# A change to a kernel

A Trainium2 kernel in raw Bass. Each change is traced through the code before it is run; then its result is given, and at the end why.

## The inputs

From the reference program:

~~~python
kernel_name = 'mk_xattn_ffn_d2_seqx_r8_5345d4'
~~~

The reference program's inputs, by name, type and shape:

~~~text
x: float32 [128, 64, 128]
ctx_1024: float32 [128, 64, 128]
L0_xattn_wq: float32 [128, 128]
L0_xattn_wk: float32 [128, 128]
L0_xattn_wv: float32 [128, 128]
L0_xattn_wo: float32 [128, 128]
L0_ffn_w1: float32 [512, 128]
L0_ffn_b1: float32 [512]
L0_ffn_w2: float32 [128, 512]
L0_ffn_b2: float32 [128]
L1_xattn_ln1_g: float32 [128]
L1_xattn_ln1_b: float32 [128]
L1_xattn_ln2_g: float32 [128]
L1_xattn_ln2_b: float32 [128]
L1_xattn_Wq: float32 [128, 1024]
L1_xattn_Wkv: float32 [128, 2048]
L1_xattn_Wo: float32 [1024, 128]
L1_ffn_Wg: float32 [128, 8]
L1_ffn_bg: float32 [8]
L1_ffn_W1: float32 [8, 128, 512]
L1_ffn_b1: float32 [8, 512]
L1_ffn_W2: float32 [8, 512, 128]
L1_ffn_b2: float32 [8, 128]
~~~

## The kernel

This version passes the check below. Parts that the changes do not touch are left out, as marked.

~~~python
import numpy as np
import concourse.bass as bass
from concourse import mybir
# ... lines 4 to 9 stand in the diff
ACT = mybir.ActivationFunctionType
AX = mybir.AxisListType
P = 128
BATCH, SEQ, D = 128, 64, 128
TILES = BATCH * SEQ // P
GT = 4
GROUPS = TILES // GT
NSEQ = 2 * GT
FF = 512
KB = FF // P
HEADS1 = 16
EXPERTS = 8
TOP = 4
EPS = 1e-5
ROUND = 12582912.0
# ... lines 25 to 52 left out
def rep(ap, axis, n):
    shape = list(ap.shape)
    return ap.unsqueeze(axis).broadcast_to(shape[:axis] + [n] + shape[axis:])
def known(*values):
    return all(isinstance(v, int) for v in values)
def walk(eng, first, last, unroll, lo, hi, step):
    for n in range(first, lo):
        step(n // unroll, n % unroll)
    with eng.Fori(lo // unroll, hi // unroll) as i:
        for k in range(unroll):
            step(i, k)
    for n in range(hi, last):
        step(n // unroll, n % unroll)
# ... lines 66 to 71 stand in the diff
    sem = s.sem
    w_const, w_l0, w_bit, w_attn, w_moe = [sem(n) for n in ("w_const", "w_l0", "w_bit", "w_attn", "w_moe")]
    s.w_moe = w_moe
    bit_abs, bit_sum, bit_q, bit_t, bit_tc = [sem(n) for n in ("bit_abs", "bit_sum", "bit_q", "bit_t", "bit_tc")]
    pr_t, pr_tc, pr_m, pr_mc = [sem(n) for n in ("prep_transposed", "prep_copied", "prep_fused", "prep_stored")]
    b1_t = sem("moe_b1_transposed")
    with ExitStack() as ctx:
        sb = lambda name, shape, dt=F32: ctx.enter_context(nc.sbuf_tensor(name, shape, dt))
        w1 = sb("w1_raw", [P, KB, D])
        w2 = sb("w2_raw", [P, FF])
        wt = sb("w_scaled", [P, 2, FF])
        wb = sb("w_ternary", [P, 2, FF], BF16)
# ... lines 84 to 87 left out
        wo = sb("Wo_raw", [P, 8, D])
# ... lines 89 to 93 left out
        def _(sp):
            sp.dma_start(s.const[:], dram["const"]).then_inc(w_const, 16)
            sp.dma_start(w1[:], dram["L0_ffn_w1"].rearrange("(k p) d -> p k d", p=P)).then_inc(w_bit, 16)
            sp.dma_start(w2[:], dram["L0_ffn_w2"]).then_inc(w_bit, 16)
# ... lines 98 to 101 left out
            for n, name in enumerate(("wq", "wk", "wv", "wo")):
                src = dram["L0_xattn_" + name].rearrange("i (a b e) -> i a b e", b=2, e=8)
                to = s.w_l0[:, n, :]
                if name == "wv":
                    for par in range(2):
                        sp.dma_start(to[:, 64 * par:64 * par + 64].rearrange("i (a e) -> i a e", e=8), src[:, :, par, :]).then_inc(w_l0, 16)
# ... lines 108 to 117 left out
            sp.dma_start(s.moe_wg[:], dram["L1_ffn_Wg"]).then_inc(w_moe, 16)
            sp.dma_start(s.moe_b2[:], dram["L1_ffn_b2"]).then_inc(w_moe, 16)
            for e in range(EXPERTS):
                sp.dma_start(s.moe_w1[:, e, :], dram["L1_ffn_W1"][e, :, :]).then_inc(w_moe, 16)
                sp.dma_start(s.moe_w2[:, e, :, :], dram["L1_ffn_W2"][e, :, :].rearrange("(k p) d -> p k d", p=P)).then_inc(w_moe, 16)
            sp.wait_ge(w_l0, 16 * 16)
        @block.gpsimd
        def _(pool):
# ... lines 126 to 130 left out
        def _(dve):
# ... lines 132 to 135 left out
            dve.tensor_reduce(absum[:, 1:2], w2[:], AX.X, ALU.add, apply_absolute_value=True).then_inc(bit_abs, 1)
# ... lines 137 to 150 left out
            dve.tensor_copy(s.bit_w2[:].rearrange("p k d -> p (k d)"), t1[:, FF:2 * FF]).then_inc(bit_tc, 1)
# ... lines 152 to 156 left out
            for n in range(8):
# ... lines 158 to 160 left out
                if n < 4:
                    dve.tensor_scalar(s.qk[:, heads, :], src, 0.125, None, ALU.mult).then_inc(pr_mc, 1)
# ... lines 163 to 165 left out
        def _(pe):
# ... lines 167 to 170 left out
            for n in range(2):
                for k in range(KB):
                    at = FF * n + P * k
# ... lines 174 to 178 left out
            for n in range(6):
                src = wq[:] if n < 2 else wkv[:]
                at = 512 * (n if n < 2 else n - 2)
# ... lines 182 to 196 left out
def autocorrelation(nc, s, x_in, ctx_in):
# ... lines 198 to 203 left out
    with ExitStack() as ctx:
        sb = lambda name, shape, dt=F32: ctx.enter_context(nc.sbuf_tensor(name, shape, dt))
        cs = [sb(f"a_ctx{n}", [P, GT, D]) for n in range(2)]
        xn = [sb(f"a_xn{n}", [P, GT, D]) for n in range(2)]
# ... lines 208 to 217 left out
        rstd = sb("a_rstd", [P, GT])
# ... lines 219 to 233 left out
        def _(sp):
            def step(i, k):
                g = 2 * i + k
                if not (known(i) and i == 0):
                    sp.wait_ge(x_loaded[k], 16 * i)
                    sp.wait_ge(m["ct"], g - 1)
                sp.dma_start(s.xg(g), xv[:, bass.ts(g, GT), :]).then_inc(x_loaded[k], 16)
                sp.dma_start(cs[k][0:64, :, :], cv[1, :, bass.ts(g, GT), :]).then_inc(c_loaded[k], 16)
                sp.dma_start(cs[k][64:128, :, :], cv[0, :, bass.ts(g, GT), :]).then_inc(c_loaded[k], 16)
            walk(sp, 0, GROUPS, 2, 2, GROUPS, step)
        @block.gpsimd
        def _(pool):
            def norm(g):
                wait(pool, m["stats"], g + 1)
                pool.tensor_tensor(rstd[:], mv[:, :, 1], s.eps[:, 0:GT], ALU.add)
                pool.drain()
                pool.tensor_tensor(rstd[:], rstd[:], s.mhalf[:, 0:GT], ALU.pow).then_inc(m["rstd"], 1)
            def step(i, k):
                g = 2 * i + k
                if not (known(i) and g + 1 >= GROUPS):
                    norm(g + 1)
                pool.wait_ge(m["weights"], g + 1)
                wait(pool, m["rows"], g - 1)
                pool.tensor_tensor(mix[k][:].rearrange("p b (h e) -> p b h e", e=8), rep(wts[:], 2, 16),
                                   rep(s.headmask.rearrange("p (h e) -> p h e", e=8), 1, NSEQ), ALU.mult).then_inc(m["mix"], 1)
# ... lines 259 to 261 left out
        def _(dve):
            def prepare(i, k):
                g = 2 * i + k
                dve.wait_ge(x_loaded[k], 16 * (i + 1))
                for j in range(GT):
                    dve.bn_stats(bst[:, j, :], s.xg(g)[:, j, :])
                dve.drain()
                for j in range(GT):
                    last = dve.bn_aggr(mv[:, j, :], bst[:, j, :])
                last.then_inc(m["stats"], 1)
                dve.wait_ge(m["rstd"], g + 1)
                wait(dve, m["spec"], 4 * (g - 1))
                for j in range(GT):
                    last = dve.tensor_scalar(xn[k][:, j, :], s.xg(g)[:, j, :], mv[:, j, 0:1], rstd[:, j:j + 1], ALU.subtract, ALU.mult)
                last.then_inc(m["xn"], 1)
            def add_out(g):
                dve.drain()
                dve.wait_ge(m["out"], g + 1)
                dve.tensor_tensor(s.xg(g), s.xg(g), OUT[:].rearrange("p (j d) -> p j d", j=GT), ALU.add).then_inc(m["x1"], 1)
            def step(i, k):
                g = 2 * i + k
                if not (known(i) and g >= GROUPS):
                    for h in range(2):
# ... lines 285 to 287 left out
                        dve.tensor_tensor(prod[k][:, 4 * h:4 * h + 4, :], QQ[:].rearrange("p (b c) -> p b c", b=4), kk[h][:],
                                          ALU.mult).then_inc(m["prod"], 1)
# ... lines 290 to 299 left out
                    dve.tensor_tensor(ev[:], v8[:, :, 0:TOP], v8[:, :, 0:1].broadcast_to([P, NSEQ, TOP]), ALU.subtract).then_inc(m["ev"], 1)
# ... lines 301 to 306 left out
                    dve.wait_ge(m["exp"], g + 1)
# ... lines 308 to 317 left out
                    dve.tensor_reduce(wts[:].rearrange("p b e -> p (b e)"), hit[:], AX.X, ALU.add).then_inc(m["weights"], 1)
# ... lines 319 to 323 left out
        def _(act):
            def step(i, k):
                g = 2 * i + k
                new, old = not (known(i) and g >= GROUPS), not (known(i) and g == 0)
                if new:
                    wait(act, m["qk"], 2 * (g - 1))
                    for j in range(GT):
                        act.wait_ge(m["spec"], 4 * g + j + 1)
                        act.activation(spec[k][:, j, :, :], SP_B[j % 2][:].rearrange("p (a c) -> p a c", a=4), ACT.Copy).then_inc(m["spec_copied"], 1)
                if old:
                    act.wait_ge(m["ct"], g)
                    wait(act, m["vt"], g - 1)
                    act.activation(ct[:], CV[:], ACT.Copy).then_inc(m["ct_copied"], 1)
                for h in range(2):
                    if new:
                        act.wait_ge(m["qk"], 2 * g + h + 1)
                        wait(act, m["prod"], 2 * g + h - 1)
                        act.activation(kk[h][:], KK[:].rearrange("p (b c) -> p b c", b=4), ACT.Copy).then_inc(m["kk_copied"], 1)
                    if old and h == 0:
                        act.wait_ge(m["vt"], g)
                        wait(act, m["mixed"], g - 1)
                        act.activation(vt[:], CV[:], ACT.Copy).then_inc(m["vt_copied"], 1)
                        act.wait_ge(m["rows"], g)
                        act.activation(rows_sb[:].rearrange("p b r -> p (b r)"), MIX[:], ACT.Copy).then_inc(m["rows_copied"], 1)
                if old:
                    act.wait_ge(m["mixed"], g)
                    wait(act, m["out"], g - 1)
                    act.activation(mixed[:].rearrange("p b r -> p (b r)"), MIX[:], ACT.Copy).then_inc(m["mixed_copied"], 1)
                if new:
                    act.wait_ge(m["ev"], g + 1)
                    wait(act, m["weights"], g)
                    act.activation(ew[:], ev[:], ACT.Exp).then_inc(m["exp"], 1)
            walk(act, 0, GROUPS + 1, 2, 2, GROUPS - 2, step)
        @block.tensor
        def _(pe):
            wq, wk, wv, wo = (s.w_l0[:, n, :] for n in range(4))
            def step(i, k):
                g = 2 * i + k
                new, old = not (known(i) and g >= GROUPS), not (known(i) and g == 0)
                if new:
                    pe.wait_ge(m["xn"], g + 1)
# ... lines 365 to 394 left out
                if old:
# ... lines 396 to 398 left out
                    for j in range(GT):
                        for u in range(2):
                            at, b = P * j + 64 * (1 - u), 2 * j + u
# ... lines 402 to 417 left out
            walk(pe, 0, GROUPS + 1, 2, 2, GROUPS - 2, step)
def bit_ffn(nc, s):
    sem = s.sem
    names = ("mv r1 amax scale q qt qt_copied h hb gelu sq amax2 scale2 q2 q2t q2t_copied product x2 xb2")
    m = {n: sem("b_" + n) for n in names.split()}
    with ExitStack() as ctx:
        sb = lambda name, shape, dt=F32: ctx.enter_context(nc.sbuf_tensor(name, shape, dt))
# ... lines 425 to 430 left out
        mx = sb("b_mx", [P, GT])
        qs = sb("b_qs", [P, GT])
        deq = [sb(f"b_deq{n}", [P, GT]) for n in range(2)]
        xc = sb("b_xc", [P, GT, D])
        xr = sb("b_xr", [P, GT, D])
# ... lines 436 to 442 stand in the diff
        tmp2 = sb("b_tmp2", [P, GT])
        mx2 = sb("b_mx2", [P, GT])
        qs2 = sb("b_qs2", [P, GT])
        deq2 = [sb(f"b_deq2{n}", [P, GT]) for n in range(2)]
        q2 = [sb(f"b_q2{n}", [P, GT, FF], BF16) for n in range(2)]
        q2t = [sb(f"b_q2t{n}", [P, KB, P], BF16) for n in range(2)]
        block = ctx.enter_context(nc.Block())
        QT = s.pb[0][:].bitcast(BF16)
        HB = s.pb[1:3]
# ... lines 452 to 454 left out
        def _(pool):
            def first(g, k):
                pool.wait_ge(m["mv"], g + 1)
                pool.tensor_tensor(tmp[:], mv[:, :, 1], s.eps[:, 0:GT], ALU.add)
# ... lines 459 to 461 left out
                pool.tensor_tensor(tmp[:], r1[:], r1[:], ALU.mult)
                pool.drain()
                pool.tensor_tensor(tmp[:], tmp[:], mv[:, :, 1], ALU.mult)
# ... lines 465 to 470 left out
                pool.tensor_tensor(s.xg(g), s.xg(g), rep(s.bit_b2[:], 1, GT), ALU.add).then_inc(m["xb2"], 1)
# ... lines 472 to 479 left out
                pool.tensor_scalar(deq[k][:], deq[k][:], s.bit_ws[:, 0:1], None, ALU.mult).then_inc(m["scale"], 1)
            def second(g, k):
                pool.wait_ge(m["sq"], 4 * g + 4)
                pool.tensor_tensor(tmp2[:], ssq[:], s.eps_ff[:, 0:GT], ALU.add)
                pool.drain()
                pool.tensor_scalar(tmp2[:], tmp2[:], 1.0 / FF, None, ALU.mult)
                pool.drain()
                pool.tensor_tensor(tmp2[:], tmp2[:], s.mhalf[:, 0:GT], ALU.pow)
                pool.drain()
                wait(pool, m["x2"], g - 1)
                pool.wait_ge(m["amax2"], 4 * g + 4)
                pool.tensor_tensor(mx2[:], am2[:], tmp2[:], ALU.mult)
                pool.drain()
                pool.tensor_scalar(mx2[:], mx2[:], 1e-5, None, ALU.max)
                pool.drain()
                pool.tensor_scalar(deq2[k][:], mx2[:], 1.0 / 127.0, None, ALU.mult)
                pool.drain()
                pool.tensor_scalar(deq2[k][:], deq2[k][:], s.bit_ws[:, 1:2], None, ALU.mult).then_inc(m["scale2"], 1)
            def step(i, k):
                g = 2 * i + k
                if not (known(i) and g + 1 >= GROUPS):
                    first(g + 1, (k + 1) % 2)
                second(g, k)
            first(0, 0)
# ... lines 504 to 511 stand in the diff
                for j in range(GT):
                    dve.bn_aggr(mv[:, j, :], bst[:, j, :])
                dve.drain()
# ... lines 515 to 520 stand in the diff
                dve.scalar_tensor_tensor(qs[:], qs[:], 127.0, rr[:], ALU.mult, ALU.mult)
                dve.drain()
                for j in range(GT):
                    dve.tensor_scalar(xr[:, j, :], xc[:, j, :], qs[:, j:j + 1], ROUND, ALU.mult, ALU.add)
                dve.drain()
                wait(dve, m["qt"], g - 1)
                dve.tensor_scalar(qb[k][:], xr[:], ROUND, None, ALU.subtract).then_inc(m["q"], 1)
            def add_out(g, k):
                dve.wait_ge(m["product"], GT * (g + 1))
                dve.wait_ge(m["xb2"], g + 1)
# ... lines 531 to 567 stand in the diff
                g = 2 * i + k
                if not (known(i) and g >= GROUPS):
                    act.wait_ge(m["qt"], g + 1)
                    wait(act, m["h"], 4 * (g - 1))
                    act.activation(qt[k][:], QT[:, 0:GT * P], ACT.Copy).then_inc(m["qt_copied"], 1)
# ... lines 573 to 582 stand in the diff
                        act.wait_ge(m["q2t"], n + 1)
                        wait(act, m["product"], n - 1)
                        act.activation(q2t[j % 2][:], T2[j % 2][:, 0:FF].rearrange("p (k c) -> p k c", k=KB), ACT.Copy).then_inc(m["q2t_copied"], 1)
            walk(act, 0, GROUPS + 1, 2, 2, GROUPS - 2, step)
        @block.tensor
        def _(pe):
            def step(i, k):
                g = 2 * i + k
                if not (known(i) and g >= GROUPS):
                    pe.wait_ge(m["q"], g + 1)
                    wait(pe, m["qt_copied"], g)
                    for j in range(GT):
                        last = pe.transpose(QT[:, P * j:P * j + P], qb[k][:, j, :], s.ident_b[:])
                    last.then_inc(m["qt"], 1)
                    pe.wait_ge(m["qt_copied"], g + 1)
                    for j in range(GT):
                        wait(pe, m["hb"], 4 * g + j - 1)
                        pe.matmul(HB[j % 2][:], qt[k][:, P * j:P * j + P], s.bit_w1[:], start=True, stop=True).then_inc(m["h"], 1)
                if not (known(i) and g == 0):
                    pe.wait_ge(m["q2"], g)
                    wait(pe, m["x2"], g - 1)
                    def product(j):
                        pe.wait_ge(m["q2t_copied"], 4 * (g - 1) + j + 1)
                        for b in range(KB):
                            last = pe.matmul(OUT[:, P * j:P * j + P], q2t[j % 2][:, b, :], s.bit_w2[:, b, :], start=b == 0, stop=b == KB - 1)
                        last.then_inc(m["product"], 1)
                    for j in range(GT):
                        n = 4 * (g - 1) + j
                        wait(pe, m["q2t_copied"], n - 1)
                        for b in range(KB):
                            last = pe.transpose(T2[j % 2][:, P * b:P * b + P], q2[1 - k][:, j, P * b:P * b + P], s.ident_b[:])
                        last.then_inc(m["q2t"], 1)
                        if j:
                            product(j - 1)
                    product(GT - 1)
            walk(pe, 0, GROUPS + 1, 2, 2, GROUPS - 2, step)
def cross_attention(nc, s, ctx_in):
# ... lines 620 to 624 left out
    with ExitStack() as ctx:
        sb = lambda name, shape, dt=F32: ctx.enter_context(nc.sbuf_tensor(name, shape, dt))
# ... lines 627 to 644 left out
        def number(i, k, off, limit):
            v = 16 * i + k + off
            return None if known(i) and not 0 <= v < limit else (v, (k + off) % 16)
# ... lines 648 to 654 left out
        def _(sp):
            def step(i, k):
                t = 4 * i + k
                if not (known(i) and i == 0):
                    sp.wait_ge(m["kvn"], t - 3)
                sp.dma_start(cs[k][0:64, :], cvw[1, t, :, :]).then_inc(c_loaded[k], 16)
                sp.dma_start(cs[k][64:128, :], cvw[0, t, :, :]).then_inc(c_loaded[k], 16)
            walk(sp, 0, TILES, 4, 4, TILES, step)
        @block.gpsimd
        def _(pool):
            def step(i, k):
                if n := number(i, k, 1, CHUNKS):
                    v, r = n
                    pool.wait_ge(m["rden"], v + 1)
                    pool.tensor_tensor(pr[r % 4][:], pr[r % 4][:], rep(rden[r % 4][:], 2, P), ALU.mult).then_inc(m["pn"], 1)
                if t := tile(i, k, 9):
                    v, r, _ = t
                    a, b = mv[r % 2], rst[r % 2]
                    pool.wait_ge(m["stats"], v + 1)
                    pool.tensor_tensor(b[:], a[:, :, 1], s.eps[:, 0:2], ALU.add)
                    pool.drain()
                    pool.tensor_tensor(b[:], b[:], s.mhalf[:, 0:2], ALU.pow)
                    pool.drain()
                    pool.tensor_tensor(tmp[:], b[:, 0:1], b[:, 0:1], ALU.mult)
                    pool.drain()
                    pool.tensor_tensor(tmp[:], tmp[:], a[:, 0, 1:2], ALU.mult)
                    pool.drain()
                    pool.tensor_scalar(tmp[:], tmp[:], EPS, None, ALU.add)
                    pool.drain()
                    pool.tensor_tensor(tmp[:], tmp[:], s.mhalf[:, 0:1], ALU.pow)
                    pool.drain()
                    pool.tensor_tensor(b[:, 0:1], b[:, 0:1], tmp[:], ALU.mult).then_inc(m["rstd"], 1)
                if t := tile(i, k, 8):
                    v, r, _ = t
                    pool.wait_ge(m["kvn"], v + 1)
                    pool.tensor_tensor(kv[r][:], kv[r][:], s.ln_g[:], ALU.mult)
                    pool.drain()
                    pool.tensor_tensor(kv[r][:], kv[r][:], s.ln_b[:], ALU.add).then_inc(m["kv"], 1)
            walk(pool, FIRST, LAST, 16, LO, HI, step)
        @block.vector
        def _(dve):
            def step(i, k):
                if n := number(i, k, 1, CHUNKS):
                    v, r = n
                    dve.wait_ge(m["exp"], v + 1)
                    dve.reciprocal(rden[r % 4][:], den[r % 4][:]).then_inc(m["rden"], 1)
# ... lines 701 to 708 left out
                if n := number(i, k, 2, CHUNKS):
                    v, r = n
                    dve.wait_ge(m["s"], v + 1)
                    dve.tensor_reduce(nmax[r % 4][:], SB[r % 2][:].rearrange("p (h c) -> p h c", h=4), AX.X, ALU.max, negate=True).then_inc(m["max"], 1)
# ... lines 713 to 720 left out
                if t := tile(i, k, 9):
# ... lines 722 to 727 left out
                    dve.bn_aggr(mv[r % 2][:, 1, :], bst[:, 1, :]).then_inc(m["stats"], 1)
                if t := tile(i, k, 8):
                    v, r, g = t
                    a, b = mv[r % 2], rst[r % 2]
                    dve.wait_ge(m["rstd"], v + 1)
# ... lines 733 to 738 left out
                if t := tile(i, k, -6):
                    v, r, g = t
                    dve.wait_ge(m["w"], v + 1)
                    dve.tensor_tensor(s.xg(g)[:, r, :], s.xg(g)[:, r, :], WB[:, 0:P], ALU.add).then_inc(m["x3"], 1)
            walk(dve, FIRST, LAST, 16, LO, HI, step)
        @block.scalar
        def _(act):
            def step(i, k):
                if n := number(i, k, 0, CHUNKS):
                    v, r = n
                    act.wait_ge(m["pt"], v + 1)
                    wait(act, m["o"], v - 1)
                    act.activation(ptc[r % 2][:], PT[:], ACT.Copy).then_inc(m["pt_copied"], 1)
                if n := number(i, k, 2, CHUNKS):
                    v, r = n
                    act.wait_ge(m["max"], v + 1)
                    wait(act, m["pt"], v - 3)
                    for h in range(4):
                        last = act.activation(pr[r % 4][:, h, :], SB[r % 2][:, P * h:P * h + P], ACT.Exp, bias=nmax[r % 4][:, h:h + 1],
                                              accum_out=den[r % 4][:, h:h + 1])
                    last.then_inc(m["exp"], 1)
                if t := tile(i, k, 6):
                    v, r, _ = t
                    act.wait_ge(m["kvt"], v + 1)
                    wait(act, m["s"], 4 * (v - 1))
                    act.activation(kvt[r % 2][:].rearrange("p a c -> p (a c)"), KVB[:, 0:256], ACT.Copy).then_inc(m["kvt_copied"], 1)
            walk(act, FIRST, LAST, 16, LO, HI, step)
        @block.tensor
        def _(pe):
            def step(i, k):
                if t := tile(i, k, 6):
                    v, r, _ = t
# ... lines 771 to 784 left out
                if n := number(i, k, 2, CHUNKS):
# ... lines 786 to 788 left out
                    wait(pe, m["exp"], v - 1)
                    for h in range(4):
                        at = 8 * half + 2 * h
                        last = pe.matmul(SB[r % 2][:, P * h:P * h + P], gs[t][:, b, at:at + 2, :],
                                         kvt[t][:, 2 * b:2 * b + 2, :], start=True, stop=True)
                    last.then_inc(m["s"], 1)
                if n := number(i, k, 0, CHUNKS):
# ... lines 796 to 801 left out
                if t := tile(i, k, -5):
                    v, r, _ = t
# ... lines 804 to 807 left out
                    last.then_inc(m["w"], 1)
                if n := number(i, k, -1, CHUNKS):
                    v, r = n
                    pe.wait_ge(m["pt_copied"], v + 1)
                    wait(pe, m["o_copied"], v)
                    pe.matmul(OB[:], kv[r // 4][:, r // 2 % 2, :], ptc[r % 2][:], start=True, stop=True).then_inc(m["o"], 1)
# ... lines 814 to 820 stand in the diff
        sb = lambda name, shape, dt=F32: ctx.enter_context(nc.sbuf_tensor(name, shape, dt))
        bst = sb("d_bn", [P, GT, 6])
        mv = sb("d_mv", [P, GT, 2])
        rst = sb("d_rstd", [P, GT])
        xn = sb("d_xn", [P, GT, D])
        xt = [sb(f"d_xT{n}", [P, GT * P]) for n in range(2)]
        lg = sb("d_logits", [P, GT, EXPERTS])
        v8 = sb("d_top8", [P, GT, EXPERTS])
        ix = sb("d_idx8", [P, GT, EXPERTS], U32)
        dv = sb("d_dv", [P, GT, EXPERTS])
        ex = sb("d_ex", [P, GT, EXPERTS])
        sm = sb("d_sum", [P, GT])
        gp = sb("d_gates", [P, GT, 2])
# ... lines 834 to 840 stand in the diff
        ov = out.rearrange("(t two) s d -> (two s) t d", two=2)
        def group(i, k, off):
            if (k + off) % 8:
                return None
            v = 2 * i + (k + off) // 8
            return None if known(i) and not 0 <= v < GROUPS else (v, (k + off) // 8 % 2)
        def number(i, k, off):
            v = 16 * i + k + off
            return None if known(i) and not 0 <= v < STEPS else (v, (k + off) % 16)
        FIRST, LO, HI, LAST = -8, 16, 112, STEPS + 2
        @block.sync
        def _(sp):
            with sp.Fori(0, GROUPS) as g:
                sp.wait_ge(m["x4"], EXPERTS * (g + 1))
                sp.dma_start(ov[:, bass.ts(g, GT), :], s.xg(g)).then_inc(m["stored"], 16)
            sp.wait_ge(m["stored"], 16 * GROUPS)
        @block.gpsimd
        def _(pool):
            with pool.Fori(0, GROUPS) as g:
                pool.wait_ge(m["stats"], g + 1)
                pool.tensor_tensor(rst[:], mv[:, :, 1], s.eps[:, 0:GT], ALU.add)
                pool.drain()
                pool.tensor_tensor(rst[:], rst[:], s.mhalf[:, 0:GT], ALU.pow).then_inc(m["rstd"], 1)
# ... lines 864 to 869 stand in the diff
                        dve.bn_stats(bst[:, j, :], s.xg(g)[:, j, :])
                    dve.drain()
                    for j in range(GT):
                        last = dve.bn_aggr(mv[:, j, :], bst[:, j, :])
                    last.then_inc(m["stats"], 1)
                if t := group(i, k, 7):
                    g, _ = t
                    dve.wait_ge(m["rstd"], g + 1)
                    wait(dve, m["xt"], g)
                    for j in range(GT):
                        last = dve.tensor_scalar(xn[:, j, :], s.xg(g)[:, j, :], mv[:, j, 0:1], rst[:, j:j + 1], ALU.subtract, ALU.mult)
                    last.then_inc(m["xn"], 1)
                if t := group(i, k, 4):
                    g, par = t
                    dve.wait_ge(m["logits"], g + 1)
                    dve.tensor_tensor(lg[:], AUX[:, 0:GT * EXPERTS].rearrange("p (j e) -> p j e", j=GT), rep(s.moe_bg[:], 1, GT), ALU.add)
# ... lines 886 to 891 left out
                    dve.tensor_tensor(dv[:], v8[:], v8[:, :, 0:1].broadcast_to([P, GT, EXPERTS]), ALU.subtract).then_inc(m["sorted"], 1)
                    dve.drain()
                    for c in range(2):
                        dve.tensor_tensor(eq[:, c, :, :], rep(s.iota_8, 1, GT), ix[:, :, c:c + 1].broadcast_to([P, GT, EXPERTS]), ALU.is_equal)
                if t := group(i, k, 3):
                    g, par = t
                    dve.wait_ge(m["exp"], g + 1)
                    dve.tensor_reduce(sm[:], ex[:], AX.X, ALU.add)
                    dve.drain()
                    dve.reciprocal(sm[:], sm[:])
                    dve.drain()
                    dve.tensor_tensor(gp[:], ex[:, :, 0:2], rep(sm[:], 2, 2), ALU.mult)
                    dve.drain()
                    dve.tensor_reduce(sm[:], gp[:], AX.X, ALU.add)
                    dve.drain()
                    dve.tensor_scalar(sm[:], sm[:], 1e-8, None, ALU.add)
                    dve.drain()
                    dve.reciprocal(sm[:], sm[:])
                    dve.drain()
                    dve.tensor_tensor(gp[:], gp[:], rep(sm[:], 2, 2), ALU.mult)
                    dve.drain()
                    for c in range(2):
                        dve.tensor_tensor(eq[:, c, :, :], eq[:, c, :, :], gp[:, :, c:c + 1].broadcast_to([P, GT, EXPERTS]), ALU.mult)
                    dve.drain()
                    dve.tensor_tensor(comb[par][:], eq[:, 0, :, :], eq[:, 1, :, :], ALU.add).then_inc(m["comb"], 1)
                if t := group(i, k, 1):
# ... lines 918 to 923 stand in the diff
                    dve.drain()
                    dve.wait_ge(m["y"], v + 1)
                    for j in range(GT):
                        last = dve.scalar_tensor_tensor(s.xg(g)[:, j, :], YB[r % 2][:, P * j:P * j + P], comb[r // 8][:, j, r % 8:r % 8 + 1],
                                                        s.xg(g)[:, j, :], ALU.mult, ALU.add)
                    last.then_inc(m["x4"], 1)
# ... lines 930 to 941 stand in the diff
                    act.activation(ex[:], dv[:], ACT.Exp).then_inc(m["exp"], 1)
                if t := group(i, k, 2):
                    g, _ = t
                    act.wait_ge(m["combt"], g + 1)
# ... lines 946 to 956 stand in the diff
            def step(i, k):
# ... lines 958 to 969 stand in the diff
                    wait(pe, m["xt_copied"], g)
                    for j in range(GT):
                        last = pe.transpose(XTB[:, P * j:P * j + P], xn[:, j, :], s.ident)
                    last.then_inc(m["xt"], 1)
                if t := group(i, k, 5):
                    g, par = t
                    if known(g) and g == 0:
                        pe.wait_ge(s.w_moe, 16 * (2 + 2 * EXPERTS))
                    pe.wait_ge(m["xt_copied"], g + 1)
                    wait(pe, m["b2"], g)
                    for j in range(GT):
                        last = pe.matmul(AUX[:, EXPERTS * j:EXPERTS * j + EXPERTS], xt[par][:, P * j:P * j + P], s.moe_wg[:], start=True, stop=True)
                    last.then_inc(m["logits"], 1)
                if t := group(i, k, 2):
                    g, par = t
                    pe.wait_ge(m["comb"], g + 1)
                    for j in range(GT):
                        last = pe.transpose(AUX[0:EXPERTS, P * j:P * j + P], comb[par][:, j, :], s.ident)
                    last.then_inc(m["combt"], 1)
                if t := group(i, k, 1):
                    g, par = t
                    pe.wait_ge(m["combt_copied"], g + 1)
                    for j in range(GT):
                        last = pe.matmul(AUX[:, P * j:P * j + P], cbt[:, P * j:P * j + P], s.moe_b2[:], start=True, stop=True)
# ... lines 994 to 1005 stand in the diff
    s = Shared()
    with ExitStack() as ctx:
        def sb(name, shape, dt=F32):
            return ctx.enter_context(nc.sbuf_tensor(name, shape, dt))
        s.sem = lambda name: ctx.enter_context(nc.semaphore(name))
        x = sb("x", [P, GROUPS, GT, D])
# ... lines 1012 to 1023 left out
        s.w_l0 = sb("w_l0", [P, 4, D])
        s.bit_w1 = sb("bit_w1", [P, FF], BF16)
        s.bit_w2 = sb("bit_w2", [P, KB, D], BF16)
        s.bit_b1 = sb("bit_b1", [P, FF])
        s.bit_b2 = sb("bit_b2", [P, D])
# ... lines 1029 to 1035 left out
        s.moe_w1 = sb("moe_w1", [P, EXPERTS, FF])
        s.moe_b1 = sb("moe_b1", [P, EXPERTS * KB])
        s.moe_w2 = sb("moe_w2", [P, EXPERTS, KB, D])
        s.moe_b2 = sb("moe_b2", [EXPERTS, D])
        s.pb = [ctx.enter_context(nc.psum_tensor(f"bank{n}", [P, 512], F32)) for n in range(8)]
# ... lines 1041 to 1060 left out
~~~

## The check

Each version is built for the chip and then run in the instruction-level simulator with its race detector on. The run must end, and the outputs must be finite and agree with the reference within bounds. A version can fail by a data race, a semaphore race, a deadlock, NaN or inf, wrong values, a read of memory that it has not written, or a refusal by the build. The simulator fills memory that was never written with NaN and refuses most reads of bytes that still belong to an earlier tile.

## Change 1, to the kernel above

~~~diff
--- before.py
+++ after.py
@@ -4,6 +4,7 @@
 from contextlib import ExitStack
 F32 = mybir.dt.float32
 BF16 = mybir.dt.bfloat16
+F16 = mybir.dt.float16
 I32 = mybir.dt.int32
 U32 = mybir.dt.uint32
 ALU = mybir.AluOpType
@@ -66,6 +67,10 @@
 def wait(eng, sem, value):
     if not known(value) or value > 0:
         eng.wait_ge(sem, value)
+def parts_product(pe, out, lhs, rhs, start=True, stop=True):
+    pe.matmul(out, lhs[0], rhs[0], start=start, stop=False)
+    pe.matmul(out, lhs[0], rhs[1], start=False, stop=False)
+    return pe.matmul(out, lhs[1], rhs[0], start=False, stop=stop)
 class Shared:
     pass
 def load_weights(nc, s, dram):
@@ -436,7 +441,7 @@
         qb = [sb(f"b_q{n}", [P, GT, D], BF16) for n in range(2)]
         qt = [sb(f"b_qt{n}", [P, GT * P], BF16) for n in range(2)]
         hb = [sb(f"b_hb{n}", [P, FF]) for n in range(2)]
-        ge = sb("b_gelu", [P, GT, FF])
+        ge = [sb(f"b_gelu{n}", [P, GT, FF]) for n in range(2)]
         junk = sb("b_junk", [P, FF])
         ssq = sb("b_ssq", [P, GT])
         am2 = sb("b_amax2", [P, GT])
@@ -504,8 +509,7 @@
             walk(pool, 0, GROUPS, 2, 2, GROUPS - 2, step)
         @block.vector
         def _(dve):
-            def prepare(i, k):
-                g = 2 * i + k
+            def prepare(g):
                 for j in range(GT):
                     dve.bn_stats(bst[:, j, :], s.xg(g)[:, j, :])
                 dve.drain()
@@ -515,6 +519,7 @@
                 dve.tensor_tensor(xc[:], s.xg(g), mv[:, :, 0:1].broadcast_to([P, GT, D]), ALU.subtract).then_inc(m["mv"], 1)
                 dve.drain()
                 dve.tensor_reduce(am[:], xc[:], AX.X, ALU.max, apply_absolute_value=True).then_inc(m["amax"], 1)
+            def quantise(g, k):
                 dve.wait_ge(m["r1"], g + 1)
                 dve.reciprocal(qs[:], mx[:])
                 dve.drain()
@@ -531,37 +536,45 @@
                 for j in range(GT):
                     last = dve.scalar_tensor_tensor(s.xg(g)[:, j, :], OUT[:, P * j:P * j + P], deq2[k][:, j:j + 1], s.xg(g)[:, j, :], ALU.mult, ALU.add)
                 last.then_inc(m["x2"], 1)
+            def hidden(g, k):
+                dve.wait_ge(m["scale"], g + 1)
+                for j in range(GT):
+                    n = 4 * g + j
+                    dve.wait_ge(m["h"], n + 1)
+                    wait(dve, m["gelu"], n - 1)
+                    dve.scalar_tensor_tensor(hb[j % 2][:], HB[j % 2][:], deq[k][:, j:j + 1], s.bit_b1[:], ALU.mult, ALU.add).then_inc(m["hb"], 1)
+                    if j:
+                        dve.wait_ge(m["gelu"], n)
+                        dve.tensor_reduce(am2[:, j - 1:j], ge[k][:, j - 1, :], AX.X, ALU.max, apply_absolute_value=True).then_inc(m["amax2"], 1)
+                dve.wait_ge(m["gelu"], 4 * g + 4)
+                dve.tensor_reduce(am2[:, 3:4], ge[k][:, 3, :], AX.X, ALU.max, apply_absolute_value=True).then_inc(m["amax2"], 1)
+            def quantise_hidden(g, k):
+                dve.wait_ge(m["scale2"], g + 1)
+                dve.reciprocal(qs2[:], mx2[:])
+                dve.drain()
+                dve.scalar_tensor_tensor(qs2[:], qs2[:], 127.0, tmp2[:], ALU.mult, ALU.mult)
+                dve.drain()
+                for j in range(GT):
+                    dve.tensor_scalar(ge[k][:, j, :], ge[k][:, j, :], qs2[:, j:j + 1], ROUND, ALU.mult, ALU.add)
+                dve.drain()
+                wait(dve, m["q2t"], 4 * (g - 1))
+                dve.tensor_scalar(q2[k][:], ge[k][:], ROUND, None, ALU.subtract).then_inc(m["q2"], 1)
             def step(i, k):
                 g = 2 * i + k
+                more = not (known(i) and g + 1 >= GROUPS)
+                if more:
+                    prepare(g + 1)
+                if not (known(i) and not 0 < g <= GROUPS):
+                    quantise_hidden(g - 1, 1 - k)
+                if more:
+                    quantise(g + 1, 1 - k)
+                if not (known(i) and g < 2):
+                    add_out(g - 2, k)
                 if not (known(i) and g >= GROUPS):
-                    dve.wait_ge(m["scale"], g + 1)
-                    for j in range(GT):
-                        n = 4 * g + j
-                        dve.wait_ge(m["h"], n + 1)
-                        wait(dve, m["gelu"], n - 1)
-                        dve.scalar_tensor_tensor(hb[j % 2][:], HB[j % 2][:], deq[k][:, j:j + 1], s.bit_b1[:], ALU.mult, ALU.add).then_inc(m["hb"], 1)
-                        if j:
-                            dve.wait_ge(m["gelu"], n)
-                            dve.tensor_reduce(am2[:, j - 1:j], ge[:, j - 1, :], AX.X, ALU.max, apply_absolute_value=True).then_inc(m["amax2"], 1)
-                    dve.wait_ge(m["gelu"], 4 * g + 4)
-                    dve.tensor_reduce(am2[:, 3:4], ge[:, 3, :], AX.X, ALU.max, apply_absolute_value=True).then_inc(m["amax2"], 1)
-                    if not (known(i) and g + 1 >= GROUPS):
-                        prepare(i + (k + 1) // 2, (k + 1) % 2)
-                if not (known(i) and g == 0):
-                    add_out(g - 1, 1 - k)
-                if not (known(i) and g >= GROUPS):
-                    dve.wait_ge(m["scale2"], g + 1)
-                    dve.reciprocal(qs2[:], mx2[:])
-                    dve.drain()
-                    dve.scalar_tensor_tensor(qs2[:], qs2[:], 127.0, tmp2[:], ALU.mult, ALU.mult)
-                    dve.drain()
-                    for j in range(GT):
-                        dve.tensor_scalar(ge[:, j, :], ge[:, j, :], qs2[:, j:j + 1], ROUND, ALU.mult, ALU.add)
-                    dve.drain()
-                    wait(dve, m["q2t"], 4 * (g - 1))
-                    dve.tensor_scalar(q2[k][:], ge[:], ROUND, None, ALU.subtract).then_inc(m["q2"], 1)
-            prepare(0, 0)
-            walk(dve, 0, GROUPS + 1, 2, 2, GROUPS - 2, step)
+                    hidden(g, k)
+            prepare(0)
+            quantise(0, 0)
+            walk(dve, 0, GROUPS + 2, 2, 2, GROUPS - 2, step)
         @block.scalar
         def _(act):
             def step(i, k):
@@ -573,10 +586,11 @@
                     for j in range(GT):
                         act.wait_ge(m["hb"], 4 * g + j + 1)
                         if j == 0:
-                            wait(act, m["q2"], g)
-                        act.activation(ge[:, j, :], hb[j % 2][:], ACT.Gelu).then_inc(m["gelu"], 1)
+                            wait(act, m["q2"], g - 1)
+                            wait(act, m["scale2"], g)
+                        act.activation(ge[k][:, j, :], hb[j % 2][:], ACT.Gelu).then_inc(m["gelu"], 1)
                         act.drain()
-                        act.activation(junk[:], ge[:, j, :], ACT.Square, accum_out=ssq[:, j:j + 1]).then_inc(m["sq"], 1)
+                        act.activation(junk[:], ge[k][:, j, :], ACT.Square, accum_out=ssq[:, j:j + 1]).then_inc(m["sq"], 1)
                 if not (known(i) and g == 0):
                     for j in range(GT):
                         n = 4 * (g - 1) + j
@@ -814,7 +828,7 @@
             walk(pe, FIRST, LAST, 16, LO, HI, step)
 def experts(nc, s, out):
     sem = s.sem
-    names = ("stats rstd xn xt xt_copied logits sorted exp comb combt combt_copied bias b2 h gelu y x4 stored")
+    names = ("w_high w_split xt_high xt_split h_high h_split stats rstd xn xt xt_copied logits sorted exp comb combt combt_copied bias b2 h gelu y x4 stored")
     m = {n: sem("d_" + n) for n in names.split()}
     STEPS = EXPERTS * GROUPS
     with ExitStack() as ctx:
@@ -834,7 +848,12 @@
         eq = sb("d_eq", [P, 2, GT, EXPERTS])
         comb = [sb(f"d_comb{n}", [P, GT, EXPERTS]) for n in range(2)]
         cbt = sb("d_combT", [EXPERTS, GT * P])
-        hs = [sb(f"d_h{n}", [P, KB, GT * P]) for n in range(2)]
+        hf = [sb(f"d_h{n}", [P, KB, GT * P]) for n in range(2)]
+        pair = lambda name, shape: [sb(f"{name}_{part}", shape, F16) for part in ("high", "rest")]
+        w1 = pair("d_w1", [P, EXPERTS, FF])
+        w2 = pair("d_w2", [P, EXPERTS, KB, D])
+        xts = [pair(f"d_xTs{n}", [P, GT * P]) for n in range(2)]
+        hs = [pair(f"d_hs{n}", [P, KB, GT * P]) for n in range(2)]
         block = ctx.enter_context(nc.Block())
         HB, YB = s.pb[0:4], s.pb[4:6]
         XTB, AUX = s.pb[6:8]
@@ -864,6 +883,15 @@
         @block.vector
         def _(dve):
             def step(i, k):
+                if known(i) and 0 <= 16 * i + k + 6 < EXPERTS:
+                    e = 16 * i + k + 6
+                    dve.wait_ge(m["w_high"], e + 1)
+                    dve.tensor_tensor(w1[1][:, e, :], s.moe_w1[:, e, :], w1[0][:, e, :], ALU.subtract)
+                    dve.tensor_tensor(w2[1][:, e, :, :], s.moe_w2[:, e, :, :], w2[0][:, e, :, :], ALU.subtract).then_inc(m["w_split"], 1)
+                if t := group(i, k, 6):
+                    g, par = t
+                    dve.wait_ge(m["xt_high"], g + 1)
+                    dve.tensor_tensor(xts[par][1][:], xt[par][:], xts[par][0][:], ALU.subtract).then_inc(m["xt_split"], 1)
                 if t := group(i, k, 8):
                     g, _ = t
                     for j in range(GT):
@@ -918,6 +946,15 @@
                     g, _ = t
                     dve.wait_ge(m["bias"], g + 1)
                     dve.tensor_tensor(s.xg(g), s.xg(g), AUX[:].rearrange("p (j d) -> p j d", j=GT), ALU.add).then_inc(m["b2"], 1)
+                if n := number(i, k, 0):
+                    v, r = n
+                    wait(dve, m["y"], v - 1)
+                    dve.wait_ge(m["gelu"], 4 * v + 4)
+                    dve.tensor_copy(hs[r % 2][0][:, 2:4, :], hf[r % 2][:, 2:4, :])
+                    dve.wait_ge(m["h_high"], v + 1)
+                    dve.tensor_tensor(hs[r % 2][1][:, 0:2, :], hf[r % 2][:, 0:2, :], hs[r % 2][0][:, 0:2, :], ALU.subtract)
+                    dve.drain()
+                    dve.tensor_tensor(hs[r % 2][1][:, 2:4, :], hf[r % 2][:, 2:4, :], hs[r % 2][0][:, 2:4, :], ALU.subtract).then_inc(m["h_split"], 1)
                 if n := number(i, k, -1):
                     v, r = n
                     g = 2 * i + (k - 1) // 8
@@ -930,12 +967,19 @@
             walk(dve, FIRST, LAST, 16, LO, HI, step)
         @block.scalar
         def _(act):
-            def step(i, k):
+            act.wait_ge(s.w_moe, 16 * (2 + 2 * EXPERTS))
+            def step(i, k):
+                if known(i) and 0 <= 16 * i + k + 8 < EXPERTS:
+                    e = 16 * i + k + 8
+                    act.activation(w1[0][:, e, :], s.moe_w1[:, e, :], ACT.Copy)
+                    act.activation(w2[0][:, e, :, :], s.moe_w2[:, e, :, :], ACT.Copy).then_inc(m["w_high"], 1)
                 if t := group(i, k, 6):
                     g, par = t
                     act.wait_ge(m["xt"], g + 1)
                     wait(act, m["h"], 4 * EXPERTS * (g - 1))
                     act.activation(xt[par][:], XTB[:], ACT.Copy).then_inc(m["xt_copied"], 1)
+                    act.drain()
+                    act.activation(xts[par][0][:], xt[par][:], ACT.Copy).then_inc(m["xt_high"], 1)
                 if t := group(i, k, 4):
                     g, _ = t
                     act.wait_ge(m["sorted"], g + 1)
@@ -946,11 +990,14 @@
                     act.activation(cbt[:], AUX[0:EXPERTS, :], ACT.Copy).then_inc(m["combt_copied"], 1)
                 if n := number(i, k, 0):
                     v, r = n
-                    wait(act, m["y"], v - 1)
+                    wait(act, m["h_split"], v - 1)
                     for b in range(KB):
                         act.wait_ge(m["h"], 4 * v + b + 1)
                         at = KB * (r % 8) + b
-                        act.activation(hs[r % 2][:, b, :], HB[b][:], ACT.Gelu_apprx_tanh, bias=s.moe_b1[:, at:at + 1]).then_inc(m["gelu"], 1)
+                        act.activation(hf[r % 2][:, b, :], HB[b][:], ACT.Gelu_apprx_tanh, bias=s.moe_b1[:, at:at + 1]).then_inc(m["gelu"], 1)
+                    act.drain()
+                    wait(act, m["y"], v - 1)
+                    act.activation(hs[r % 2][0][:, 0:2, :], hf[r % 2][:, 0:2, :], ACT.Copy).then_inc(m["h_high"], 1)
             walk(act, FIRST, LAST, 16, LO, HI, step)
         @block.tensor
         def _(pe):
@@ -958,12 +1005,12 @@
                 if n := number(i, k, 0):
                     v, r = n
                     if r % 8 == 0:
-                        pe.wait_ge(m["xt_copied"], 2 * i + k // 8 + 1)
-                        if known(i) and v == 0:
-                            pe.wait_ge(s.w_moe, 16 * (2 + 2 * EXPERTS))
+                        pe.wait_ge(m["xt_split"], 2 * i + k // 8 + 1)
+                    if known(i) and v < EXPERTS:
+                        pe.wait_ge(m["w_split"], v + 1)
                     for b in range(KB):
                         wait(pe, m["gelu"], 4 * v + b - 3)
-                        pe.matmul(HB[b][:], s.moe_w1[:, r % 8, P * b:P * b + P], xt[r // 8][:], start=True, stop=True).then_inc(m["h"], 1)
+                        parts_product(pe, HB[b][:], [part[:, r % 8, P * b:P * b + P] for part in w1], [part[:] for part in xts[r // 8]]).then_inc(m["h"], 1)
                 if t := group(i, k, 6):
                     g, par = t
                     pe.wait_ge(m["xn"], g + 1)
@@ -994,12 +1041,12 @@
                     last.then_inc(m["bias"], 1)
                 if n := number(i, k, -1):
                     v, r = n
-                    pe.wait_ge(m["gelu"], 4 * v + 4)
+                    pe.wait_ge(m["h_split"], v + 1)
                     wait(pe, m["x4"], v - 1)
                     for j in range(GT):
                         for b in range(KB):
-                            last = pe.matmul(YB[r % 2][:, P * j:P * j + P], hs[r % 2][:, b, P * j:P * j + P], s.moe_w2[:, r % 8, b, :],
-                                             start=b == 0, stop=b == KB - 1)
+                            last = parts_product(pe, YB[r % 2][:, P * j:P * j + P], [part[:, b, P * j:P * j + P] for part in hs[r % 2]],
+                                                 [part[:, r % 8, b, :] for part in w2], b == 0, b == KB - 1)
                     last.then_inc(m["y"], 1)
             walk(pe, FIRST, LAST, 16, LO, HI, step)
 def build(nc, dram, out):
~~~

### Trace

**Step 1. The hunks.**
- Globals: adds `F16`.
- `parts_product`: three chained matmuls into one PSUM region.
- `bit_ffn` buffers: `ge` becomes two tiles, +8 KiB per partition.
- DVE in `bit_ffn`: `prepare` is split into `prepare` and `quantise`. `hidden`, `quantise_hidden` and `add_out` are reordered, `add_out` runs two groups late, and the walk ends at `GROUPS + 2`.
- ACT in `bit_ffn`: waits `q2 >= g-1` and `scale2 >= g`, writes `ge[k]`.
- `experts` names: six new semaphores.
- `experts` buffers: `hf`, and fp16 pairs `w1`, `w2`, `xts`, `hs`.
- DVE in `experts`: weight split, xt split, hidden split.
- ACT: early `w_moe` wait, weight copies, the high part of xt, the gelu target `hf`, half of the high part of h.
- PE: waits `xt_split`, `w_split`, `h_split`, and uses `parts_product`.

**Step 2. DVE walk in `bit_ffn`.** Steps 0 and 1 are unrolled, `Fori(1, 7)` covers 2 to 13, then 14 to 17 follow.
- g=0: `prepare(1)`, `quantise(1,1)`, `hidden(0,0)`.
- g=1: `prepare(2)`, `quantise_hidden(0,0)`, `quantise(2,0)`, `hidden(1,1)`.
- g=2: adds `add_out(0,0)`.
- g=15: `quantise_hidden(14,0)`, `add_out(13,1)`, `hidden(15,1)`.
- g=16: `quantise_hidden(15,1)`, `add_out(14,0)`.
- g=17: `not 0 < g <= GROUPS` skips quantising, and `add_out(15,1)` runs.

Every group is handled once, with the right parity.

**Step 3. Can this order deadlock?** At DVE step g, `quantise_hidden(g-1)` waits `scale2 >= g`, that is Pool `second(g-1)`. Pool runs `first(g)` before it, which needs `mv >= g+1` from DVE step g-1. `second(g-1)` needs `sq` and `amax2 >= 4g`, from `hidden(g-1)`, and `x2 >= g-2`, from `add_out(g-3)` at step g-1. `quantise(g+1)` needs `first(g+1)`, the next Pool item, with `mv >= g+2` already given, and `qt >= g` from PE step g-1. `add_out(g-2)` needs `product >= 4(g-1)` from PE step g-1, whose `x2 >= g-2` is already met. `hidden(g)` needs h from PE step g and gelu from ACT step g. That gelu waits `q2 >= g-1` and `scale2 >= g`, both met. At g=2 the values are 1 and 2. The printed lines hold no cycle.

**Step 4. Is `ge[k]` overwritten early?** Gelu of group g reuses the tile of g-2. `q2 >= g-1` counts groups 0 to g-2, so its last reader has finished. `ssq` is a single tile: Pool reads it at the start of `second(g-1)`, and the new `wait(act, m["scale2"], g)` closes that. `am2` is rewritten by `hidden(g)` after `quantise_hidden(g-1)` waited on `scale2 >= g`. `tmp2` is rewritten by `second(g)` after `sq >= 4g+4`, which requires `hb` of `hidden(g)`, after DVE's drained read of `tmp2`.

**Step 5. `deq`, `deq2`, `mv`, `am`.** `second(g)` writes `deq2[k]` after `x2 >= g-1`, so `add_out(g-2)` has read it. `first(g+2)` writes `deq[k]` after `mv >= g+3`, raised by `prepare(g+2)` after `hidden(g)`. The removed order put `scale >= g+2` before `prepare(g+2)`. Now only `r1 >= g+2` and `scale >= g+1` precede it. Does Pool still read `mv` or `am` after `r1`? The line with that increment is left out. DVE reads `mx` and `rr` right after the `r1` wait, so both must be finished by then. `mx` is the scaled maximum and `rr` the root, the evident consumers of `am` and `mv`. The printed line after them touches only `deq` and `bit_ws`. Nothing printed shows a late read, but this stays a residual risk.

**Step 6. xg in `bit_ffn`.** Pool adds `bit_b2` to `xg(g)` within `first(g)`, after `mv`, whose increment sits on the last reader in `prepare`. `add_out` waits `xb2 >= g+1` with its own g. This is ordered.

**Step 7. Weight split in `experts`.** The walk starts at n=-8. ACT handles e=n+8 at n=-8 to -1, and DVE handles e=n+6 at n=-6 to 1. PE uses expert e at n=e after `w_split >= e+1`. For e=7, DVE is at n=1 and PE at n=7. The tail n=112 and later gives no e. `w_moe` is waited on by ACT for 288, and DVE reads the raw weights after `w_high`. The PE read of `moe_wg` keeps its own wait. Each increment sits on the second of two in-order operations, and each operation writes a distinct tile.

**Step 8. xt split.** Group g goes through PE, ACT and DVE at n=8g-6. ACT waits `h >= 32(g-1)`, so groups up to g-2 have finished with `xts[par]`. DVE's read of `xt[par]` for g-2 precedes `xt_split`, which PE waited on before those h. A drain separates the two ACT copies. DVE's wait on `xt_high` at the top of the step needs `xn`, raised at n-1, and PE's h(n), which needs only gelu(n-1). No cycle forms. PE needs `xt_split >= g+1` at n=8g, six steps later.

**Step 9. Hidden split.** At v=0, ACT writes `hf[0]`, drains, copies blocks 0 and 1 to `hs[0][0]` and raises `h_high` to 1. DVE waits `gelu >= 4`, copies blocks 2 and 3, waits `h_high >= 1`, subtracts the first half, drains and subtracts the second. The drain covers its own `tensor_copy`; by the Trainium skill's VectorE page, engine order alone does not make a same-engine read-after-write safe. At v=2, ACT waits `h_split >= 1`, so hf of v=0 is free, then `y >= 1`, so hs of v=0 is free. DVE waits `y >= 1` too. At v=127 the waits are `h_split >= 126` and `y >= 126`, and `y` of 127 comes at n=128.

**Step 10. Cycle among y, h_split and x4?** PE at step v does h(v), which needs gelu(v-1), then y(v-1), which needs `h_split >= v` from DVE step v-1 and `x4 >= v-2`. DVE at step v does split(v), then x4(v-1), which needs `y >= v`. ACT at step v needs `y >= v-1` from PE step v-1. All of these point backwards or to an earlier item. The router items at n=8g-4, -3, -2 and -1 precede the number items in DVE and ACT, and wait for none of them in the same step.

**Step 11. PSUM chains.** `parts_product` sets start only on the first matmul and stop only on the last, and for y only when b==0 and b==KB - 1. For y, four j regions share a bank one after another. A start clears bits, not data (the Trainium skill's PSUM page), and region j is complete before j+1 starts, so its sums remain. For h, each b has its own bank, guarded by `gelu >= 4v+b-3`.

**Step 12. Legality and precision.** Both matmul operands are fp16, N is 512 or 128, and the output is fp32. The subtraction takes fp32 and fp16 from SBUF, and VectorE computes in fp32. High plus rest keeps about 21 bits, and the dropped rest×rest term is near 2^-22. For weights near 0.05 the rest's subnormal grain is about 6e-8. Router logits still use fp32 `xt`, so selection does not move.

**Step 13. Space.** `experts` grows by 16+16+4+16 = 52 KiB. The printed tiles come to about 78 KiB there, plus x 32, raw MoE 32 and smaller shared tiles, so a sum far below 208 KiB is likely. The full total cannot be formed. Six semaphores are a small growth.

**Step 14. Weighing.** No fault follows from the printed lines. The riskiest new access is DVE's `prepare(g+2)` overwriting `mv` and `am` without the later `scale` wait. `dve.wait_ge(m["r1"], g + 1)` in `quantise` closes it as far as the printed uses show. The `ge`/`ssq` reuse is closed by ACT's two waits. The forecast is a pass.

Verdict before the run: it passes the check (chance of passing: 85 in 100).

### Result

The version passed the check.

## Why change 1 passed

A near version deadlocked:

~~~text
DeadlockException: Deadlock detected!
simulate(): machine quiescent with 33 timeline(s) still parked — deadlock:
  core 0 I-11803: parked on SemWait { wait: SyncWait { sync_type: semaphore, id: 207, ant_name: Some("d_x4"), wait_mode: sem_ge_reg, wait_value: None, wait_reg: Some("SP_tmp_6127") }, receive_overhead_ns: 0 }
  core 0 I-6156: parked on SemWait { wait: SyncWait { sync_type: semaphore, id: 191, ant_name: Some("d_stats"), wait_mode: sem_ge_reg, wait_value: None, wait_reg: Some("Pool_tmp_6153") }, receive_overhead_ns: 35 }
[cut]
~~~

From that version to this one:

~~~diff
--- before.py
+++ after.py
@@ -889,13 +889,4 @@
                     dve.tensor_tensor(w1[1][:, e, :], s.moe_w1[:, e, :], w1[0][:, e, :], ALU.subtract)
                     dve.tensor_tensor(w2[1][:, e, :, :], s.moe_w2[:, e, :, :], w2[0][:, e, :, :], ALU.subtract).then_inc(m["w_split"], 1)
-                if n := number(i, k, 0):
-                    v, r = n
-                    wait(dve, m["y"], v - 1)
-                    dve.wait_ge(m["gelu"], 4 * v + 4)
-                    dve.tensor_copy(hs[r % 2][0][:, 2:4, :], hf[r % 2][:, 2:4, :])
-                    dve.wait_ge(m["h_high"], v + 1)
-                    dve.tensor_tensor(hs[r % 2][1][:, 0:2, :], hf[r % 2][:, 0:2, :], hs[r % 2][0][:, 0:2, :], ALU.subtract)
-                    dve.drain()
-                    dve.tensor_tensor(hs[r % 2][1][:, 2:4, :], hf[r % 2][:, 2:4, :], hs[r % 2][0][:, 2:4, :], ALU.subtract).then_inc(m["h_split"], 1)
                 if t := group(i, k, 6):
                     g, par = t
@@ -956,4 +947,13 @@
                     dve.wait_ge(m["bias"], g + 1)
                     dve.tensor_tensor(s.xg(g), s.xg(g), AUX[:].rearrange("p (j d) -> p j d", j=GT), ALU.add).then_inc(m["b2"], 1)
+                if n := number(i, k, 0):
+                    v, r = n
+                    wait(dve, m["y"], v - 1)
+                    dve.wait_ge(m["gelu"], 4 * v + 4)
+                    dve.tensor_copy(hs[r % 2][0][:, 2:4, :], hf[r % 2][:, 2:4, :])
+                    dve.wait_ge(m["h_high"], v + 1)
+                    dve.tensor_tensor(hs[r % 2][1][:, 0:2, :], hf[r % 2][:, 0:2, :], hs[r % 2][0][:, 0:2, :], ALU.subtract)
+                    dve.drain()
+                    dve.tensor_tensor(hs[r % 2][1][:, 2:4, :], hf[r % 2][:, 2:4, :], hs[r % 2][0][:, 2:4, :], ALU.subtract).then_inc(m["h_split"], 1)
                 if n := number(i, k, -1):
                     v, r = n
~~~

The tightest place is the position of DVE's new `number(i, k, 0)` block: it stands after every `group` item of the step.

At n = 4, g = 1, ACT first runs `act.wait_ge(m["sorted"], g + 1)`, which needs 2. Only afterwards does it run the gelus of v = 4 and raise `h_high` to 5. DVE raises `sorted` in its own `group(i, k, 4)` item of that step, whose logits come from PE at n = 3. In the passing version DVE does this before `dve.wait_ge(m["gelu"], 4 * v + 4)`, which needs 20.

In the near version the split stood before that item. DVE waited for 20 gelus, of which ACT had issued 16, while ACT waited for `sorted` 2. This is a certain cycle by the code: each engine runs its stream in order. At n = -4 no v exists, so n = 4 is the first such step.

The message prints SP parked on `d_x4` and Pool on `d_stats`. Both are raised by DVE, and Pool's next group would come from DVE's `group(i, k, 8)` at n = 8. They are likely followers of the stuck DVE; the part naming DVE and ACT is cut.

On a chip. No chip run of this version is shown, and a pass in the simulator leaves that open.

The trace in hindsight. The forecast was right. Step 10 decided it: router items "precede the number items in DVE and ACT", which is exactly what the near version broke, though the step named no `sorted`/`gelu` pair and ran no trip at n = 4.

One false step. Step 8 says PE's h(n) "needs only gelu(n-1)". At n = 2 it also waits for `w_split` to reach 3, which DVE supplies at n = -4, so no cycle follows.

Step 5 rested on left-out Pool lines and a guess about who reads `am` and `mv`; the pass settles that for the simulator. Step 12 guessed the weight size, and step 13 could not form the full space total; the result settles both for this check.

To carry over. When a cross-engine handshake is added to a software-pipelined step, write out each engine's item order and check, at the steps where periodic items are active, that no engine waits for a partner's later item before raising what the partner's earlier item awaits.
